# A change to a kernel

A Trainium2 kernel in raw Bass. Each change is traced through the code before it is run; then its result is given, and at the end why.

## The inputs

From the reference program:

~~~python
kernel_name = 'mk_gnn_resnorm_d1_gnn_r8_4b4870'
~~~

The reference program's inputs, by name, type and shape:

~~~text
x: float32 [6250, 128]
src: int32 [200000]
dst: int32 [200000]
edge_type_32: int32 [200000]
node_type_16: int32 [6250]
L0_gnn_Wk: float32 [2, 16, 128, 128]
L0_gnn_Wq: float32 [2, 16, 128, 128]
L0_gnn_Wv: float32 [2, 16, 128, 128]
L0_gnn_Wa: float32 [2, 16, 128, 128]
L0_gnn_Watt: float32 [2, 8, 32, 16, 16]
L0_gnn_Wmsg: float32 [2, 8, 32, 16, 16]
L0_gnn_pri: float32 [2, 8, 32]
L0_gnn_skip: float32 [2, 16]
L0_gnn_ln_g: float32 [2, 128]
L0_gnn_ln_b: float32 [2, 128]
L0_gnn_ff_w: float32 [128, 128]
L0_gnn_ff_b: float32 [128]
~~~

## The kernel

This version passes the check below. Parts that the changes do not touch are left out, as marked.

~~~python
from contextlib import ExitStack
import numpy as np
import concourse.bass as bass
from concourse import mybir
F32 = mybir.dt.float32
BF16 = mybir.dt.bfloat16
I32 = mybir.dt.int32
ALU = mybir.AluOpType
ACT = mybir.ActivationFunctionType
AX = mybir.AxisListType.X
ds = bass.ds
P = 128
N, E, D = 6250, 200000, 128
H, HS, NT, RT, L = 8, 16, 16, 32, 2
# ... lines 15 to 17 left out
CT = 16
QT = CT // 4
# ... lines 20 to 27 left out
REC = D + H
ITEMS = NK + NT - 1
QDUMP = NPAD + P
TP = 8
# ... lines 32 to 34 left out
ONE = 1
# ... lines 36 to 38 left out
assert ET % GT == 0 and FULL == P - 1 and CT * H == P
def program(nc, x, src, dst, etype, ntype, Wk, Wq, Wv, Wa, Watt, Wmsg, pri, skip, ln_g, ln_b, ff_w, ff_b, out):
# ... lines 41 to 58 left out
    part_d = dram("part_d", (EP, REC))
    max_d = dram("max_d", (ET * H, 2))
# ... lines 61 to 71 left out
    before = sb(whole, "before", [P, P])
# ... lines 73 to 125 left out
    with nc.Block() as block:
# ... lines 127 to 129 left out
        def _(pool):
# ... lines 131 to 134 left out
            pool.iota(iota_hp[:], [[1, CT], [0, H]], base=0, channel_multiplier=0,
# ... lines 136 to 221 left out
    turn_ps = ps(st, "turn_ps", [P, 2, 512])
    by_tile = lambda a: a.rearrange("(g t) -> t g", t=GT)
    with nc.Block() as block:
# ... lines 225 to 259 left out
        def _(dve):
            dve.wait_ge(s_load, 64)
            dve.wait_ge(s_i, 1)
            dve.tensor_tensor(local_g[:], rank_g[:], rank_g[:, :, 0:1].broadcast_to([GT, NG, P]), ALU.subtract).then_inc(s_dve, 1)
# ... lines 264 to 276 left out
            dve.tensor_tensor(hot_high[:], lane[0:GT, 0:NK].unsqueeze(1).broadcast_to([GT, NG, NK]),
                              high[:].unsqueeze(2).broadcast_to([GT, NG, NK]), ALU.is_equal)
            dve.tensor_tensor(hot_low[:], lane[0:GT, :].unsqueeze(1).broadcast_to([GT, NG, P]),
                              low[:].unsqueeze(2).broadcast_to([GT, NG, P]), ALU.is_equal).then_inc(s_dve, 1)
            dve.wait_ge(s_span, 48)
            dve.tensor_tensor(move_c[:], span_c[:, 0, 0:1].broadcast_to([NCH, CT]), span_c[:, 0, :], ALU.subtract)
# ... lines 283 to 289 left out
            dve.tensor_tensor(window_bf[:], rank_g[:], base_g[:].unsqueeze(2).broadcast_to([GT, NG, P]), ALU.subtract).then_inc(s_win, 1)
        @block.scalar
        def _(act):
            for g in range(NG):
                act.wait_ge(s_pe, g + 1)
                act.copy(local_c[:, g * GT:(g + 1) * GT], turn_ps[:, g % 2, 0:GT])
                act.copy(row_c[:, g * GT:(g + 1) * GT], turn_ps[:, g % 2, GT:2 * GT]).then_inc(s_act, 1)
        @block.tensor
        def _(pe):
            pe.wait_ge(s_load, 64)
            pe.wait_ge(s_dve, 1)
            for g in range(NG):
                if g >= 2:
                    pe.wait_ge(s_act, g - 1)
                for i, tile in enumerate((local_g, row_g)):
                    last = pe.transpose(turn_ps[:, g % 2, i * GT:(i + 1) * GT], tile[:, g, :], ident[0:GT, 0:GT])
# ... lines 306 to 336 left out
    with nc.Block() as block:
# ... lines 338 to 362 left out
        def _(sp):
# ... lines 364 to 366 left out
            sp.dma_start(types[:, 0:N], ntype.rearrange("(a n) -> a n", a=1).broadcast_to([NT, N])).then_inc(s_load, 16)
# ... lines 368 to 370 left out
        def _(dve):
# ... lines 372 to 407 left out
            dve.tensor_tensor(edges[:, :, 0, :], edges[:, :, 0, :], info[:, :, 0:1].broadcast_to([P, NK, P]), ALU.is_equal)
# ... lines 409 to 448 left out
    def project(tag, source, weight, result, cols, typed=True, sync=None, gpsimd=None):
# ... lines 450 to 458 left out
        with nc.Block() as block:
# ... lines 460 to 473 left out
            def copy_round(act, i):
                act.wait_ge(s_turn, i * U + U)
                act.wait_ge(s_prod, ONE + i * U)
                act.copy(turned[:], stage_ps[:, 0:U, :]).then_inc(s_turned, 1)
            @block.scalar
            def _(act):
                act.sem_inc(s_prod, ONE)
# ... lines 481 to 507 left out
            def _(dve):
                dve.memset(mask[:], 0.0).then_inc(s_free, 3)
                with dve.Fori(0, rounds) as i:
                    for b in range(U):
                        n = i * U + b
                        if not typed:
                            dve.wait_ge(s_prod, ONE + n + 1)
# ... lines 515 to 521 left out
                        dve.wait_ge(s_prod, ONE + n + 1)
# ... lines 523 to 534 left out
    def norm_rows(dve, s, count, s_square, s_root, rows, square, mean, var, finish):
        def wide(a, ks):
            return a[:, ks].unsqueeze(2).broadcast_to([P, ks.stop - ks.start, D])
# ... lines 538 to 560 left out
    with nc.Fori(0, L) as l:
# ... lines 562 to 586 left out
        def load_edge_w(sp):
            for h in range(H):
                sp.dma_start(pri_c[h * HS:(h + 1) * HS, :], pri[ds(l, 1), h, :].broadcast_to([HS, RT])).then_inc(s_ew, 16)
            for i, w in enumerate((Watt, Wmsg)):
                for h in range(H):
                    rows = slice(h * HS, (h + 1) * HS)
                    cols = slice(h * HS % HALF, h * HS % HALF + HS)
                    sp.dma_start(edge_w[rows, i, :, cols], w[ds(l, 1), h, :, :, :].rearrange("a t i o -> i (a t) o")
                                 ).then_inc(s_ew, 16)
            sp.wait_ge(s_ew, 16 * 3 * H)
# ... lines 597 to 616 left out
        with nc.Block() as block:
# ... lines 618 to 628 left out
            def _(pool):
                for s in (s_kc, s_vc):
                    pool.sem_inc(s, ONE)
                with pool.Fori(0, NK // TU) as i:
                    for j in range(TU):
                        pool.wait_ge(s_row, i * TU + j + 1)
                        for q in range(NPC):
                            n = (i * TU + j) * NPC + q
                            pool.wait_ge(s_kc, ONE + (n + 1) * 2)
                            pool.wait_ge(s_vc, ONE + (n + 1) * 2)
# ... lines 639 to 659 left out
            def _(pe):
                pe.wait_ge(s_stage, 1)
                turn(pe, 0)
                with pe.Fori(0, NK // TU) as i:
                    for j in range(TU):
                        n = i * TU + j
                        pe.wait_ge(s_turned, n + 1)
                        for g in range(RT // TG):
# ... lines 668 to 670 left out
                            ts = slice(g // 2 * TP, (g // 2 + 1) * TP)
                            pe.wait_ge(s_scaled, g // 2 + 1)
                            for a, (bank, s, s_copied) in enumerate(((k_ps, s_k, s_kc), (v_ps, s_v, s_vc))):
                                rows = half_of(a, g)
                                if g >= 2:
                                    pe.wait_ge(s_copied, ONE + n * (RT // TG) + g - 1)
                                else:
                                    pe.wait_ge(s_copied, ONE + n * (RT // TG))
                                pe.matmul(bank[:, g % 2, :], kv_t[rows, slot[j], a, :],
                                          edge_w[rows, a, ts, :].rearrange("p t o -> p (t o)"),
# ... lines 681 to 689 left out
            def _(dve):
                dve.wait_ge(s_turn, 1)
                dve.tensor_copy(kv_t[:, 0], kvt_ps[:, 0]).then_inc(s_turned, 1)
                for q in range(NPC):
                    ts = slice(q * TP, (q + 1) * TP)
                    dve.scalar_tensor_tensor(edge_w[:, 0, ts], edge_w[:, 0, ts], HS ** -0.5,
                                             pri_c[:, ts].unsqueeze(2).broadcast_to([P, TP, HALF]), ALU.mult, ALU.mult).then_inc(s_scaled, 1)
# ... lines 697 to 733 left out
        pv = sb(st, "pv", [P, 2, CT, REC])
        sums = sb(st, "sums", [P, 2, CT, REC])
# ... lines 736 to 738 left out
        turn_ps = ps(st, "turn_ps", [P, 4, P])
        sum_ps = ps(st, "sum_ps", [P, 3, 512])
        with nc.Block() as block:
            two = lambda n: [sem(f"e_{n}{b}") for b in range(2)]
            (s_idx, s_q, s_loc, s_flag, s_of, s_to, s_qe, s_kq, s_score, s_turn, s_turned, s_scan, s_below, s_exp,
             s_prob, s_pcol, s_used, s_ends, s_endsd, s_out, s_go) = (two(n) for n in (
                 "idx", "q", "loc", "flag", "of", "to", "qe", "kq", "score", "turn", "turned", "scan", "below",
                 "exp", "prob", "pcol", "used", "ends", "endsd", "out", "go"))
# ... lines 747 to 757 left out
            def _(pool):
                for s in (*s_turn, *s_used, *s_endsd, *s_out, *s_sumc, *(s for quarters in s_pv for s in quarters)):
                    pool.sem_inc(s, ONE)
                with pool.Fori(0, NCH // 2) as i:
                    for b in range(2):
                        pool.wait_ge(s_idx[b], i + 1)
                        pool.sem_inc(s_go[0], 1)
                        for t in range(CT):
                            if t % QT == 0:
                                pool.wait_ge(s_pv[b][t // QT], ONE + i)
                                pool.sem_inc(s_go[0], 1)
                            pool.indirect_dma_start(out=kv_e[:, b, t, :], out_offset=None, in_=table_d,
                                                    in_offset=bass.IndirectOffsetOnAxis(ap=row_s[:, b, t:t + 1], axis=0)
                                                    ).then_inc(s_kv[b][t // QT], 16)
            def kvs(eng, b, q, i):
                eng.wait_ge(s_kv[b][q], l * (NCH // 2 * 16 * QT) + (i + 1) * 16 * QT)
            def load_ranks(sp, c, b, i, first=False):
                if not first:
                    sp.wait_ge(s_qe[b], i * 4)
                sp.dma_start(local_b[:, b, :], loc_d[ds(c, 1), 0, :].broadcast_to([P, CT * P])).then_inc(s_loc[b], 16)
                slow = sp.value_load(slow_r[0:1, ds(c, 1)], min_val=0, max_val=1)
                with sp.If(slow == 0):
                    r = sp.value_load(first_r[0:1, ds(c * CT, 1)], min_val=0, max_val=NPAD)
                    sp.dma_start(q_w[:, b, 0, :], q_d[ds(r, P), :]).then_inc(s_q[b], 16)
                with sp.Else():
                    for t in range(CT):
                        r = sp.value_load(first_r[0:1, ds(c * CT + t, 1)], min_val=0, max_val=NPAD)
                        sp.dma_start(q_w[:, b, t, :], q_d[ds(r, P), :]).then_inc(s_win, 16)
                    sp.wait_ge(s_win, 16 * CT)
                    sp.sem_clear(s_win)
                    sp.sem_inc(s_q[b], 16)
            @block.sync
            def _(sp):
                for b in range(2):
                    load_ranks(sp, b, b, 0, first=True)
                with sp.Fori(0, NCH // 2) as i:
                    for b in range(2):
                        c = i * 2 + b
                        sp.wait_ge(s_turn[b], ONE + i)
                        sp.sem_inc(s_go[1], 1)
                        for d, rows in ((0, fwd_d), (1, rev_d)):
                            sp.dma_start(flag[:, b, d, :], rows[ds(c, 1), :, :].rearrange("a t e -> t (a e)")).then_inc(s_flag[b], 16)
                        load_ranks(sp, c + 2, b, i + 1)
                for b in range(2):
                    sp.wait_ge(s_q[b], (NCH // 2 + 1) * 16)
            def spread_ranks(dve, c, b, i):
                dve.wait_ge(s_loc[b], (i + 1) * 16)
                for q in range(4):
                    dve.tensor_scalar(of_rank[:, b, q * QT:(q + 1) * QT, :].rearrange("p t e -> p (t e)"),
                                      local_b[:, b, q * QT * P:(q + 1) * QT * P], part[:], None, ALU.is_equal).then_inc(s_of[b], 1)
            def place_edges(dve, c, b, i, q):
                dve.wait_ge(s_used[b], ONE + i)
                dve.tensor_tensor(to_rank[:, b, q * QT:(q + 1) * QT], lane[:].unsqueeze(1).broadcast_to([P, QT, P]),
                                  local_c[:, ds(c * CT + q * QT, QT)].unsqueeze(2).broadcast_to([P, QT, P]), ALU.is_equal
                                  ).then_inc(s_to[b], 1)
            @block.vector
            def _(dve):
                for b in range(2):
                    spread_ranks(dve, b, b, 0)
                for q in range(4):
                    place_edges(dve, 0, 0, 0, q)
                with dve.Fori(0, NCH // 2) as i:
                    for b in range(2):
                        c = i * 2 + b
                        for q in range(4):
                            ts = slice(q * QT, (q + 1) * QT)
                            dve.wait_ge(s_qe[b], i * 4 + q + 1)
                            kvs(dve, b, q, i)
                            dve.tensor_tensor(kq[:, ts], kv_e[:, b, ts, 0:D], qe_ps[:, q * QT * D:(q + 1) * QT * D].rearrange(
                                "p (t f) -> p t f", t=QT), ALU.mult).then_inc(s_kq[b], 1)
                            dve.wait_ge(s_kq[b], i * 4 + q + 1)
                            dve.tensor_reduce(score[:, q * QT * H:(q + 1) * QT * H], kq[:, ts].rearrange("p t (h d) -> p (t h) d", h=H),
                                              AX, ALU.add).then_inc(s_score[b], 1)
                            if q in (1, 2):
                                place_edges(dve, c + 1, 1 - b, i + b, 2 * q - 2)
                                place_edges(dve, c + 1, 1 - b, i + b, 2 * q - 1)
                        dve.wait_ge(s_turned[b], i + 1)
                        dve.tensor_tensor_scan(run_max[:], turn_ps[:, 1, :], score_t[:], -BIG, ALU.add, ALU.max).then_inc(s_scan[b], 1)
                        dve.wait_ge(s_scan[b], i * 2 + 1)
                        dve.tensor_tensor_scan(rank_max[:, ::-1], turn_ps[:, 2, ::-1], run_max[:, ::-1], -BIG, ALU.add, ALU.max
                                               ).then_inc(s_scan[b], 1)
                        dve.wait_ge(s_scan[b], i * 2 + 2)
                        dve.tensor_tensor(below[:], score_t[:], rank_max[:], ALU.subtract).then_inc(s_below[b], 1)
                        spread_ranks(dve, c + 2, b, i + 1)
# ... lines 842 to 850 stand in the diff
                for b in range(2):
                    act.copy(row_s[:, b, :], row_c[:, b * CT:(b + 1) * CT]).then_inc(s_idx[b], 1)
                with act.Fori(0, NCH // 2) as i:
                    for b in range(2):
                        c = i * 2 + b
                        for q in range(4):
                            kvs(act, b, q, i)
                        act.copy(row_s[:, b, :], row_c[:, ds((c + 2) * CT, CT)]).then_inc(s_idx[b], 1)
                        act.wait_ge(s_turn[b], ONE + i + 1)
                        act.copy(score_t[:], turn_ps[:, 0, :]).then_inc(s_turned[b], 1)
                        act.wait_ge(s_below[b], i + 1)
                        act.activation(prob_t[:], below[:], ACT.Exp).then_inc(s_exp[b], 1)
                        act.wait_ge(s_endsd[b], ONE + i * 16)
                        act.copy(ends_max[:, b, :], rank_max[:, 0:P:P - 1]).then_inc(s_ends[b], 1)
                        act.wait_ge(s_ends[b], i + 1)
                        act.dma_start(ends_d[ds(c, 1), :, :].rearrange("a p k -> p (a k)"), ends_max[:, b, :]).then_inc(s_endsd[b], 16)
                        act.wait_ge(s_prob[b], i + 1)
                        act.wait_ge(s_used[b], ONE + i)
                        act.copy(pv[:, b, :, D:REC], turn_ps[:, 3, :].rearrange("p (t h) -> p t h", t=CT)).then_inc(s_pcol[b], 1)
                        act.wait_ge(s_out[b], ONE + i * 16)
                        for n, (t0, t1) in enumerate(batches):
                            if n == len(batches) - 1:
                                act.wait_ge(s_used[b], ONE + i + 1)
                            elif n % 3 == 2:
                                act.wait_ge(s_sum[2], c + 1)
                            else:
                                act.wait_ge(s_sum[n % 3], c * 2 + n // 3 + 1)
                            last = act.copy(sums[:, b, t0:t1, :], sum_ps[:, n % 3, 0:(t1 - t0) * REC].rearrange("p (t f) -> p t f", f=REC)
                                            ).then_inc(s_sumc[n % 3], 1)
                        for k in range(3):
                            act.wait_ge(s_sumc[k], ONE + c * 2 + 2)
                        act.dma_start(out_d[ds(c, 1), :, :, :].rearrange("a j t f -> j (a t) f"), sums[:, b]).then_inc(s_out[b], 16)
                for b in range(2):
                    act.wait_ge(s_out[b], ONE + NCH // 2 * 16)
                    act.wait_ge(s_endsd[b], ONE + NCH // 2 * 16)
            def spread_q(pe, slow, b, q, i):
                for t in range(q * QT, (q + 1) * QT):
                    rows = q_w[:, b, 0, :] if t == 0 else q_w[:, b, ds(slow * t, 1), :].rearrange("p a f -> p (a f)")
                    last = pe.matmul(qe_ps[:, t * D:(t + 1) * D], of_rank[:, b, t, :], rows, start=True, stop=True)
                last.then_inc(s_qe[b], 1)
            @block.tensor
            def _(pe):
                slow = pe.value_load(slow_r[0:1, 0:1], min_val=0, max_val=1)
                pe.wait_ge(s_q[0], 16)
                pe.wait_ge(s_of[0], 4)
                for q in range(4):
                    spread_q(pe, slow, 0, q, 0)
                with pe.Fori(0, NCH // 2) as i:
                    for b in range(2):
                        c = i * 2 + b
                        slow = pe.value_load(slow_r[0:1, ds(c + 1, 1)], min_val=0, max_val=1)
                        pe.wait_ge(s_q[1 - b], (i + b + 1) * 16)
                        pe.wait_ge(s_of[1 - b], (i + b + 1) * 4)
                        for q in range(3):
                            pe.wait_ge(s_kq[b], i * 4 + q + 1)
                            spread_q(pe, slow, 1 - b, q, i + b)
                        pe.wait_ge(s_score[b], (i + 1) * 4)
                        pe.transpose(turn_ps[:, 0, :], score[:], ident[:])
                        pe.wait_ge(s_flag[b], (i + 1) * 32)
                        for d in range(2):
                            last = pe.matmul(turn_ps[:, 1 + d, :], spread[:], flag[:, b, d, :], start=True, stop=True)
                        last.then_inc(s_turn[b], 1)
                        spread_q(pe, slow, 1 - b, 3, i + b)
                        pe.wait_ge(s_exp[b], i + 1)
                        pe.transpose(turn_ps[:, 3, :], prob_t[:], ident[:]).then_inc(s_prob[b], 1)
                        pe.wait_ge(s_to[b], (i + 1) * 4)
                        pe.wait_ge(s_pcol[b], i + 1)
                        for n, (t0, t1) in enumerate(batches):
                            pe.wait_ge(s_pv[b][(t1 - 1) // QT], ONE + i + 1)
                            pe.wait_ge(s_sumc[n % 3], ONE + c * 2 + n // 3)
                            for t in range(t0, t1):
                                last = pe.matmul(sum_ps[:, n % 3, (t - t0) * REC:(t - t0 + 1) * REC], to_rank[:, b, t, :],
                                                 pv[:, b, t, :], start=True, stop=True)
                            last.then_inc(s_sum[n % 3] if n < len(batches) - 1 else s_used[b], 1)
        st.close()
        st = ExitStack()
        part_f = sb(st, "part_f", [GT, NG, REC])
        part_l = sb(st, "part_l", [GT, NG, REC])
        part_m = sb(st, "part_m", [GT, NG, 2 * H])
        wide = sb(st, "wide", [GT, NG, 4, D])
        cont_b = sb(st, "cont_b", [P, ET])
        through = sb(st, "through", [P, ET])
# ... lines 933 to 940 left out
        with nc.Block() as block:
# ... lines 942 to 950 left out
            def _(sp):
                sp.dma_start(part_f[:], first_rows).then_inc(s_load, 16)
                sp.dma_start(part_m[:], max_d.rearrange("(g t h) k -> t g (h k)", t=GT, h=H)).then_inc(s_load, 16)
                for tile, array in ((cont_b, cont_d), (through, single_d)):
                    sp.dma_start(tile[:], array.rearrange("(a n) -> a n", a=1).broadcast_to([P, ET])).then_inc(s_load, 16)
# ... lines 956 to 985 left out
            def _(dve):
# ... lines 987 to 989 left out
                for g in range(NG):
                    for j, a in enumerate((part_f[:, g, D:REC], part_l[:, g, D:REC], pm[:, g, :, 0], pm[:, g, :, 1])):
                        last = dve.tensor_copy(wide[:, g, j, :].rearrange("t (h d) -> t h d", h=H),
                                               a.unsqueeze(2).broadcast_to([GT, H, HS]))
# ... lines 994 to 1031 left out
                for g in range(NG):
                    dve.wait_ge(s_back, g + 1)
                    dve.tensor_copy(part_f[:, g, 0:D], back_ps[0:GT, g % 2, 0:D])
                    dve.tensor_copy(part_f[:, g, D:REC], back_ps[0:GT, g % 2, D:2 * D:HS]).then_inc(s_rec, 1)
        st.close()
        st = ExitStack()
        agg = sb(st, "agg", [P, NK, REC])
# ... lines 1039 to 1041 left out
        inv = sb(st, "inv", [P, NK, H])
# ... lines 1043 to 1047 left out
        with nc.Block() as block:
# ... lines 1049 to 1051 left out
            def _(sp):
                with sp.Fori(0, NT) as t:
                    sp.dma_start(w_a[:, ds(t, 1), :], Wa.rearrange("l t i o -> i (l t) o")[:, ds(l * NT + t, 1), :]).then_inc(s_w, 16)
                sp.dma_start(skip_b[:], skip[ds(l, 1), :].broadcast_to([P, NT])).then_inc(s_w, 16)
                sp.dma_start(scale_b[:, 0, :], ln_g[ds(l, 1), :].broadcast_to([P, D])).then_inc(s_w, 16)
                sp.dma_start(scale_b[:, 1, :], ln_b[ds(l, 1), :].broadcast_to([P, D])).then_inc(s_w, 16)
# ... lines 1058 to 1068 left out
            def _(dve):
                dve.memset(lin[:], 0.0)
                dve.tensor_tensor(hot[:], lane[:, 0:NT].unsqueeze(1).broadcast_to([P, NK, NT]),
                                  type_c[:].unsqueeze(2).broadcast_to([P, NK, NT]), ALU.is_equal)
# ... lines 1073 to 1077 left out
                dve.tensor_tensor(hot[:], hot[:], skip_b[:].unsqueeze(1).broadcast_to([P, NK, NT]), ALU.mult).then_inc(s_v, 1)
                dve.wait_ge(s_v, 3)
                dve.tensor_reduce(alpha[:], hot[:], AX, ALU.add)
                for g in range(NK // AG):
                    ks = slice(g * AG, (g + 1) * AG)
                    dve.wait_ge(s_agg[g], l * (16 * AG) + 16 * AG)
                    dve.tensor_scalar(inv[:, ks], agg[:, ks, D:REC], 1e-30, None, ALU.max).then_inc(s_v, 1)
# ... lines 1085 to 1087 left out
                    dve.tensor_tensor(inv[:, ks], inv[:, ks], busy_c[:, ks].unsqueeze(2).broadcast_to([P, AG, H]), ALU.mult).then_inc(s_v, 1)
                    dve.wait_ge(s_v, 6 + g * 3)
                    dve.tensor_tensor(hag[:, ks].rearrange("p k (h d) -> p k h d", h=H),
                                      agg[:, ks, 0:D].rearrange("p k (h d) -> p k h d", h=H),
                                      inv[:, ks].unsqueeze(3).broadcast_to([P, AG, H, HS]), ALU.mult)
        project("pa", hag, w_a, lin, D)
        with nc.Block() as block:
# ... lines 1095 to 1102 left out
            def _(dve):
                for n, ks in enumerate(HALVES):
# ... lines 1105 to 1114 left out
                    dve.tensor_tensor(lin[:, ks], lin[:, ks],
                                      alpha[:, ks].unsqueeze(2).broadcast_to([P, ks.stop - ks.start, D]), ALU.mult).then_inc(s_v, 1)
                    dve.wait_ge(s_v, c + 5)
                    dve.tensor_tensor(h_sb[:, ks], lin[:, ks], h_sb[:, ks], ALU.add).then_inc(s_v, 1)
                def scale_shift(ks, count):
                    over_k = lambda a: a.unsqueeze(1).broadcast_to([P, ks.stop - ks.start, D])
# ... lines 1121 to 1134 left out
    with nc.Block() as block:
        s_w = sem("f_w")
        @block.sync
        def _(sp):
            sp.dma_start(w_f[:], ff_w).then_inc(s_w, 16)
            sp.dma_start(b_f[:], ff_b.rearrange("(a d) -> a d", a=1).broadcast_to([P, D])).then_inc(s_w, 16)
# ... lines 1141 to 1152 left out
    with nc.Block() as block:
# ... lines 1154 to 1159 left out
        def _(dve):
            for n, ks in enumerate(HALVES):
                dve.tensor_tensor(y[:, ks], y[:, ks], x_s[:, ks], ALU.add).then_inc(s_v, 1)
                dve.wait_ge(s_v, 2 * n + 1)
                dve.tensor_tensor(y[:, ks], y[:, ks], b_f[:].unsqueeze(1).broadcast_to([P, ks.stop - ks.start, D]), ALU.add).then_inc(s_v, 1)
# ... lines 1165 to 1193 left out
~~~

## The check

Each version is built for the chip and then run in the instruction-level simulator with its race detector on. The run must end, and the outputs must be finite and agree with the reference within bounds. A version can fail by a data race, a semaphore race, a deadlock, NaN or inf, wrong values, a read of memory that it has not written, or a refusal by the build. The simulator fills memory that was never written with NaN and refuses most reads of bytes that still belong to an earlier tile.

## Change 1, to the kernel above

~~~diff
--- before.py
+++ after.py
@@ -842,9 +842,10 @@
                         dve.wait_ge(s_pcol[b], i + 1)
                         for q in range(4):
                             ts = slice(q * QT, (q + 1) * QT)
+                            prob = turn_ps[:, 3, q * QT * H:(q + 1) * QT * H].rearrange("p (t h) -> p t h", t=QT)
                             dve.tensor_tensor(pv[:, b, ts, 0:D].rearrange("p t (h d) -> p t h d", h=H),
                                               kv_e[:, b, ts, D:2 * D].rearrange("p t (h d) -> p t h d", h=H),
-                                              pv[:, b, ts, D:REC].unsqueeze(3).broadcast_to([P, QT, H, HS]),
+                                              prob.unsqueeze(3).broadcast_to([P, QT, H, HS]),
                                               ALU.mult).then_inc(s_pv[b][q], 1)
             @block.scalar
             def _(act):
~~~

### Trace

1. There is one hunk, in the vector block of the edge phase. It adds `prob = turn_ps[:, 3, q * QT * H:(q + 1) * QT * H].rearrange("p (t h) -> p t h", t=QT)`. It changes the second input of the `pv[:, b, ts, 0:D]` multiply from SBUF `pv[:, b, ts, D:REC]` to that PSUM view. No wait, increment, output or allocation changes.

2. Shapes. QT = 4 and H = 8, so q = 0 takes columns 0:32, q = 1 takes 32:64 and q = 3 takes 96:128, all inside the 128 columns of slot 3. The view is [128, 4, 8], and `unsqueeze(3).broadcast_to([P, QT, H, HS])` gives [128, 4, 8, 16], matching the output and `kv_e`. The scalar engine's copy uses `turn_ps[:, 3, :].rearrange("p (t h) -> p t h", t=CT)`, so column t*8+h is the weight of tile t, head h. For q = 2, t = 8..11 starts at column 64 = 2*32. The values are the same ones that the copy puts in `pv`.

3. Operand legality. The Trainium skill's PSUM page allows a Vector instruction one tensor input from PSUM; a second would read as zeros. Here `kv_e` is gathered by DMA, which cannot reach PSUM, so it is SBUF, and `prob` is the only PSUM input. The output is SBUF `pv`. The t and h steps are contiguous, and the last step, 0, is the same as in the old broadcast.

4. Is slot 3 written before the read? PE: `pe.transpose(turn_ps[:, 3, :], prob_t[:], ident[:]).then_inc(s_prob[b], 1)`. ACT: `wait_ge(s_prob[b], i + 1)`, then the copy with `.then_inc(s_pcol[b], 1)`. DVE: `dve.wait_ge(s_pcol[b], i + 1)`. For i = 0, b = 0: s_prob[0] reaches 1, s_pcol[0] reaches 1, then DVE reads. `s_pcol` is not among the semaphores pre-incremented on pool, and `wait_ge(s_pcol[b], i + 1)` carries no ONE. The chain holds on every trip.

5. Could PE overwrite slot 3, or write elsewhere in its bank, during the four reads? `turn_ps` is [P, 4, P]; the scan, score and transpose slots take 4*128*4 = 2048 bytes if fp32, one bank, so any slot write matters. After `s_prob` at c = 0, PE's next writes go to `sum_ps`, then to `qe_ps` through `spread_q`. Its next write into `turn_ps` is the slot 0 transpose of c = 1, behind `pe.wait_ge(s_score[b], (i + 1) * 4)`, here s_score[1] >= 4.

6. Who raises s_score[1] to 4? Only the four `tensor_reduce` of DVE's b = 1 pass, queued after the four multiplies of b = 0. The vector queue is strict FIFO, and the skill's VectorE page says that the next operation does not start until the pipe is empty. The last reduce also waits on s_kq[1], raised by a later DVE multiply, so its completion lies behind the earlier reads. In a middle trip, i = 24, b = 1, PE's next slot write is at i = 25, b = 0 and needs s_score[0] >= 104, again raised after the reads. The old code needed no such edge for slot 3; here it exists already.

7. Does ACT touch that bank while DVE reads? The skill's PSUM page counts even read against read as a collision. ACT's slot 3 copy completes before `s_pcol`. Its next access is `act.copy(score_t[:], turn_ps[:, 0, :])`, behind `act.wait_ge(s_turn[b], ONE + i + 1)` of the next half. That increment follows PE's wait on `s_score`, so it comes after the DVE reads. In between, ACT reads `sum_ps`, whose slots are 512 columns each, separate tiles from `turn_ps`.

8. Last trip: at i = NCH//2 - 1, b = 1, no further PE write to `turn_ps` follows inside this block, and the multiplies end the DVE body. The next layer's use lies past the end of the block.

9. Does losing the read of `pv[..., D:REC]` drop an order? The write there remains for the sum matmuls, and PE keeps `wait_ge(s_pcol[b], i + 1)`. DVE's overwrite of `pv[:, b, :, 0:D]` still sits behind `s_pcol`, which ACT raises after `wait_ge(s_used[b], ONE + i)`. The release of `kv_e` through `s_pv` is unchanged, and so is every count, so no new cycle can arise.

10. Precision: the factor now comes straight from PSUM; if `pv` is narrower, the product is only less rounded. Its declaration shows no dtype, and either case stays near the reference.

11. The riskiest access is DVE's read of slot 3 against PE's next slot 0 transpose in the same bank, and `pe.wait_ge(s_score[b], (i + 1) * 4)` closes it. The forecast is a pass.

Verdict before the run: it passes the check (chance of passing: 93 in 100).

### Result

The version passed the check. It also gave the right result on a Trainium2 chip.

## Why change 1 passed

A near version failed with a data race:

~~~text
PsumBankConflict: PSUM bank conflict (core 0): Activation READ(turn_ps_) and the earlier DVE READ(turn_ps_) both use PSUM bank 4, partitions 0-31, and nothing orders them: the earlier instruction is DVE instruction #700 and engine Activation is only synchronized with DVE instructions through #692.
Prior Instruction I-5680 : DVE TensorTensor out=[dt.float32@pv_set+1632:[[4352, 128], [136, 4], [1, 128]]] in=[dt.float32@kv_e_set+3200:[[8192, 128], [256, 4], [1, 128]], dt.float32@turn_ps__set+480:[[512, 128], [1, 32], [0, 16]]] op=AluOpType.mult  update:S[e_pv03]++1
[cut]
~~~

From that version to this one:

~~~diff
--- before.py
+++ after.py
@@ -840,6 +840,5 @@
                         dve.tensor_tensor(below[:], score_t[:], rank_max[:], ALU.subtract).then_inc(s_below[b], 1)
                         spread_ranks(dve, c + 2, b, i + 1)
-                        dve.wait_ge(s_used[b], ONE + i)
-                        dve.wait_ge(s_prob[b], i + 1)
+                        dve.wait_ge(s_pcol[b], i + 1)
                         for q in range(4):
                             ts = slice(q * QT, (q + 1) * QT)
~~~

The risk is the new DVE read of `turn_ps[:, 3, ...]` sharing its PSUM bank with the scalar engine's read of the same slot, `act.copy(pv[:, b, :, D:REC], turn_ps[:, 3, :]...)`. The Trainium skill's PSUM page says two engines collide on one bank and quadrant, reads against reads included.

`dve.wait_ge(s_pcol[b], i + 1)` keeps it right. `s_pcol` is incremented by that copy itself, so its read is over before the four multiplies start.

The near version waited on `s_used` and `s_prob` instead. `s_prob` comes from PE's transpose, which releases ACT and DVE together. The message names DVE #700 with input offset 480 = 3*128 + 96 and update `e_pv03`: the q = 3 multiply of b = 0. ACT is synchronized with DVE only through #692, likely the `below` subtract, followed by four `spread_ranks` operations and four multiplies. The ACT read is likely the `pv` copy; the cut message does not show it.

`s_pcol` also covers both dropped waits, since ACT passes `s_prob` and `s_used` before copying.

Afterwards PE waits on `s_pv` in its sum matmuls before its next `turn_ps` write, and ACT's next read waits on `s_turn`.

The trace in hindsight. Steps 4 and 7 decided it: the copy's `s_pcol` increment comes before the DVE read. Step 6 is false where it says "the next operation does not start until the pipe is empty": the VectorE page adds that a next op that is not held starts earlier. The order holds anyway, through `pe.wait_ge(s_pv[b][(t1 - 1) // QT], ONE + i + 1)`, which the trace did not use for it. Recounted: s_score[0] needs 104 at i = 25, and the four slots fill 2048 bytes. Step 5's "if fp32" and step 10's open dtype are answered by the near version's message: `turn_ps` and `pv` are float32. Step 11 ranked PE's later write as riskiest; the near run showed the ACT read. The `batches` line is left out.

To carry over. When a Vector operand moves from an SBUF copy to the PSUM source, check that something orders it against the other engine's read of that bank, such as a wait on completion of that read, and not merely that both wait on the PE write: reads by two engines on one bank and quadrant collide too.
